# A change to a kernel

A Trainium2 kernel in raw Bass. Each change is traced through the code before it is run; then its result is given, and at the end why.

## The inputs

From the reference program:

~~~python
kernel_name = 'mk_prb_d1_jaxref_r8_654f49'
~~~

The reference program's inputs, by name, type and shape:

~~~text
L0_attn_x: float32 [2, 1024, 128]
L0_attn_Wq: float32 [128, 128]
L0_attn_Wk: float32 [128, 128]
L0_attn_Wv: float32 [128, 128]
L0_attn_Wo: float32 [128, 128]
L0_attn_lambda_q1: float32 [8]
L0_attn_lambda_k1: float32 [8]
L0_attn_lambda_q2: float32 [8]
L0_attn_lambda_k2: float32 [8]
L0_ffn_W1: float32 [128, 32]
L0_ffn_b1: float32 [32]
L0_ffn_W2: float32 [32, 8]
L0_ffn_b2: float32 [8]
L0_ffn_Wa: float32 [8, 128, 512]
L0_ffn_Wb: float32 [8, 512, 128]
~~~

## The kernel

This version passes the check below. Parts that the changes do not touch are left out, as marked.

~~~python
from contextlib import ExitStack
import math
import numpy as np
import concourse.bass as bass
from concourse import mybir
ALU = mybir.AluOpType
ACT = mybir.ActivationFunctionType
F32 = mybir.dt.float32
F32R = mybir.dt.float32r
I32 = mybir.dt.int32
AX = mybir.AxisListType
P = 128
BATCH, SEQ = 2, 1024
TOKENS = BATCH * SEQ
TILES = TOKENS // P
TB = SEQ // P
BANK = 512
CHUNKS = TOKENS // BANK
CB = SEQ // BANK
HEADS, SUBHEADS, DQ, DV = 8, 16, 8, 16
# ... lines 21 to 25 left out
QUAD = 32
GJ = P // QUAD
GB = SUBHEADS // GJ
GROUPS = BATCH * GB
PROD_ROWS = 3 * DQ
MAX_ROW = PROD_ROWS
ZONES, TOP_K, FF, ROUTER = 8, 3, 512, 32
FC = FF // P
PICKS = TOP_K * BATCH
UZ = CB * FC
UNITS = PICKS * UZ
H_LEAD = 3
H_BUFS = 4
ROT_BUFS = 6
WARM_UP = 30
STEPS = SEQ // BANK * TB
# ... lines 42 to 82 stand in the diff
            return ctx.enter_context(nc.semaphore(name))
        ps = ctx.enter_context(nc.psum_tensor("ps", [P, 8, BANK], F32))
        base = (nc.sbuf_base + 31) // 32 * 32
        ctx.enter_context(nc.sbuf_tensor("arena", [P, ARENA // 4], F32))
        def region(start, *parts):
            at, made = start, []
            for name, shape, dt in parts:
# ... lines 90 to 103 stand in the diff
            ("ss", [P, CHUNKS, QUAD], F32), ("sd", [P, CHUNKS, QUAD], F32), ("sums", [P, CHUNKS], F32), ("pooled", [P, BATCH], F32), ("hid", [ROUTER, BATCH], F32), ("rt", [BATCH, 256], F32),
            ("wbc", [P, PICKS], F32), ("pick", [BATCH, TOP_K], I32), ("lam_p", [DQ, 2], F32), ("lam_e", [P, 2], F32),
            ("lt", [P, 8], F32), ("epsc", [P, 1], F32), ("limit", [P, 1], F32), ("lnt", [P, 2, TB], F32), ("comb", [P, 2 * QUAD], F32),
# ... lines 107 to 117 stand in the diff
        (zT, Vg), r3b = region(
            r2, ("zT", [P, TOKENS], F32), ("Vg", [P, 2, TB, 2, QUAD], F32))
        (wa_raw, wb_raw, waH, waL, wb_f, h, rot), r4 = region(
# ... lines 121 to 123 left out
            ("rot", [P, ROT_BUFS, 2, BANK], F32))
        (E, A, AT, rsum, U), r4b = region(
# ... lines 126 to 132 stand in the diff
        RES = XN
        sq = [V1[:, k * BANK:(k + 1) * BANK] for k in range(2)]
        k_scr = nc.dram_tensor("k_scr", (GROUPS, GJ, PROD_ROWS, SEQ), F32, kind="Internal").ap()
        q_scr = nc.dram_tensor("q_scr", (GROUPS, P, SEQ), F32, kind="Internal").ap()
        def products(th):
            return AT[:, th, :].rearrange("p (k c) -> p k c", c=QUAD)[:, :, 0:DV]
# ... lines 139 to 146 stand in the diff
        xt_done, xh_done, xl_done, id_done = sem("xt_done"), sem("xh_done"), sem("xl_done"), sem("id_done")
        wh_done, w_split = sem("wh_done"), sem("w_split")
        proj_done, rot_done, rope_done, ropeh_done, ropel_done = (
            sem("proj_done"), sem("rot_done"), sem("rope_done"), sem("ropeh_done"), sem("ropel_done"))
        v_done, v_out = sem("v_done"), sem("v_out")
        sums_done, pool_done, hid_ps, hid_sb, logit_ps, negl, expl, wsel, wb_ps, wbc_done = (
            sem("sums_done"), sem("pool_done"), sem("hid_ps"), sem("hid_sb"), sem("logit_ps"),
            sem("negl"), sem("expl"), sem("wsel"), sem("wb_ps"), sem("wbc_done"))
        pick_done = sem("pick_done")
        lam_prod, lam_ps, lam_exp, comb_done = sem("lam_prod"), sem("lam_ps"), sem("lam_exp"), sem("comb_done")
        dch = sem("dch")
# ... lines 158 to 165 stand in the diff
        heads_ps, sq_done, ss_done, std_done, rcp_done, rms_done, an_done, ant_done, o_ps, o_done = (
            sem("heads_ps"), sem("sq_done"), sem("ss_done"), sem("std_done"), sem("rcp_done"), sem("rms_done"),
            sem("an_done"), sem("ant_done"), sem("o_ps"), sem("o_done"))
        block = ctx.enter_context(nc.Block())
        @block.sync
        def _(sp):
# ... lines 172 to 194 stand in the diff
                    for s in places:
                        if kind:
                            dst = k_scr[b * GB:(b + 1) * GB].rearrange("g j (s r) t -> (g j) s r t", r=DQ)[:, s]
# ... lines 198 to 254 stand in the diff
                             RES[:, c * FC:(c + 1) * FC, :]).then_inc(out_done, 16)
            sp.wait_ge(out_done, 16 * CHUNKS)
        @block.gpsimd
# ... lines 258 to 263 stand in the diff
            def wa_zone(e):
                par = e % 2
                pool.wait_ge(raw_in[par], 32 * (e // 2 + 1))
# ... lines 267 to 273 left out
            for m in range(2 * BATCH * CB):
# ... lines 275 to 288 left out
                nc.gpsimd.tensor_tensor(ropeL[:, n % 2, c * BANK:(c + 1) * BANK], rope[:, m % 2, :],
                                        ropeH[:, n % 2, c * BANK:(c + 1) * BANK],
                                        ALU.subtract).then_inc(ropel_done, 1)
# ... lines 292 to 300 stand in the diff
            def v_group(i, par):
                pool.sem_inc(pool_waited, 1)
                nc.gpsimd.tensor_copy(Vg[:, par].rearrange("p a h d -> p (a h d)"),
                                      V1[:, bass.ts(i, TB * 2 * QUAD)]).then_inc(vg_done, 1)
# ... lines 305 to 328 stand in the diff
            act.dma_start(w_in[:], wqkv).then_inc(w_arr, 16)
            act.dma_start(tab[:], tables).then_inc(tab_in, 16)
            act.wait_ge(fills, 1)
# ... lines 332 to 363 left out
            act.wait_ge(negl, 1)
# ... lines 365 to 408 stand in the diff
                    act.wait_ge(ss_done, c - 1)
                nc.scalar.activation(sq[c % 2], ps[:, HEADS_BANK[c], :], ACT.Square).then_inc(sq_done, 1)
            def roots(c, end):
                act.wait_ge(ss_done, end)
                nc.scalar.activation(sd[:, c:end, :], ss[:, c:end, :], ACT.Sqrt, scale=1.0 / DV,
                                     bias=epsc[:, 0:1]).then_inc(std_done, 1)
            def evacuate(a, th):
                act.wait_ge(e_free, 2 + TB * (a + 1))
# ... lines 417 to 425 stand in the diff
                act.wait_ge(o_ps, k + 1)
# ... lines 427 to 429 left out
        def _(dve):
# ... lines 431 to 479 left out
            def wb_zone(e):
                par = e % 2
# ... lines 482 to 488 stand in the diff
                                    negate=True).then_inc(negl, 1)
# ... lines 490 to 508 left out
            place = cst[0:BATCH, C_PLACE:C_PLACE + TOP_K * ZONES].rearrange("b (r e) -> b r e", e=ZONES)
            zone = cst[0:BATCH, C_ZONE:C_ZONE + TOP_K * ZONES].rearrange("b (r e) -> b r e", e=ZONES)
# ... lines 511 to 525 left out
            nc.vector.tensor_copy(wbc[:], ps[:, 7, 64:64 + PICKS]).then_inc(wbc_done, 1)
            dve.wait_ge(wbc_done, 1)
            rotary(5)
# ... lines 529 to 576 stand in the diff
                                                ALU.subtract, ALU.subtract))
# ... lines 578 to 585 left out
            link(nc.vector.tensor_tensor(nlc, nl, cc, ALU.mult))
# ... lines 587 to 601 stand in the diff
                if part < 2:
                    h = slice(part * BANK // 2, (part + 1) * BANK // 2)
                    nc.vector.transpose(AT[:, th, h], A[:, th, h]).then_inc(at_done, 1)
                else:
                    dve.wait_ge(at_done, 2 * a + 2)
                    nc.vector.reciprocal(rsum[:, th, :],
                                         AT[:, th, :].rearrange("p (k c) -> p k c", c=QUAD)[:, :, DV]).then_inc(rsum_done, 1)
# ... lines 609 to 613 left out
            def square_sums(c):
                dve.wait_ge(sq_done, c + 1)
                nc.vector.tensor_reduce(ss[:, c, :], sq[c % 2].rearrange("p (n v) -> p n v", v=DV), AX.X,
                                        ALU.add).then_inc(ss_done, 1)
# ... lines 618 to 625 left out
            def normalise(c, count):
                nc.vector.scalar_tensor_tensor(
                    X[:, c * FC:(c + 1) * FC, :].rearrange("p n (h v) -> p (n h) v", v=DV),
                    ps[:, HEADS_BANK[c], :].rearrange("p (n v) -> p n v", v=DV), 1.0 - LAMBDA_INIT,
                    sd[:, c, :].unsqueeze(2).broadcast_to([P, QUAD, DV]), ALU.mult, ALU.mult).then_inc(an_done, 1)
# ... lines 631 to 651 stand in the diff
            normalise(1, 2)
# ... lines 653 to 657 left out
        def _(pe):
            mm = nc.tensor.matmul
# ... lines 660 to 672 left out
            def three(o, lh, ll, rh, rl, start, stop):
                mm(o, lh, rh, start=start, stop=False)
                mm(o, lh, rl, start=False, stop=False)
                return mm(o, ll, rh, start=False, stop=stop)
# ... lines 677 to 718 left out
            project(11)
# ... lines 720 to 791 stand in the diff
                    pe.wait_ge(comb_done, 1)
                    pe.wait_ge(slot_read, SLOTS)
                for g in range(GB):
                    a, rows = 2 * (b * GB + g) + th, 2 * QUAD * (g % 2)
                    pe.wait_ge(u_free, 2 + a + 1)
# ... lines 797 to 855 stand in the diff
            def product(c, count):
# ... lines 857 to 873 left out
def shape_constants():
# ... lines 875 to 883 left out
    c[0:BATCH, C_ZONE:C_ONE] = np.tile(np.arange(ZONES), TOP_K)
# ... lines 885 to 925 left out
~~~

## The check

Each version is built for the chip and then run in the instruction-level simulator with its race detector on. The run must end, and the outputs must be finite and agree with the reference within bounds. A version can fail by a data race, a semaphore race, a deadlock, NaN or inf, wrong values, a read of memory that it has not written, or a refusal by the build. The simulator fills memory that was never written with NaN and refuses most reads of bytes that still belong to an earlier tile.

## Change 1, to the kernel above

~~~diff
--- before.py
+++ after.py
@@ -42,41 +42,55 @@
 ALL_STEPS = GROUPS * STEPS
 UG = TB * GJ
 ALL_UNITS = GROUPS * UG
-BEHIND = 4
-LEAD = 24
-LEAD_AT = (4, 5, 6, 7, 8, 9, 10, 11, 12, 13, 14, 15, 16, 17, 18, 20, 21, 22, 24, 25, 26, 28, 29, 30)
-assert len(LEAD_AT) == LEAD
-HALF_SLOTS = 2 * UG // 2 + 1
-PAIR_SLOTS = 4 * HALF_SLOTS
+ALL_PAIRS = ALL_UNITS // 2
+KQ_BUFS = 3
+LEAD_STEPS = tuple(range(3, 22)) + (22, 24, 26, 28) + tuple(range(30, 47, 2))
+LEAD = len(LEAD_STEPS)
 SLOTS = 2 * ALL_UNITS + 2 * GROUPS
+MAX_STEPS = 116
 NB = BANK // QUAD
 HALF_U = NB * DV
-PAIR = 2 * STEPS
-PAIRS = GROUPS // 2
 ARENA = 206 * 1024
 C_ID, C_E0, C_E1, C_SEL, C_TRI, C_PLACE, C_ZONE, C_ONE, C_END = 0, 128, 192, 256, 512, 576, 600, 624, 752
-LEAD_RING, RING, B_PV = (4, 5), (4, 5, 7), 6
-assert PAIR_SLOTS % len(RING) == 0
-def unit_slot(v):
-    return 2 * v + max(0, (v - 2) // (UG // 2))
-LEAD_SLOTS = unit_slot(LEAD)
-HEADS_AT = (21, 22, 29)
+RING, B_PV = (4, 5, 7), 6
+def unit_slot(o):
+    return 2 * o + max(0, (o // 2 - 1) // 8)
+def half_slot(hx):
+    return min(33 * hx + 36, SLOTS - 1)
+def lead_ring(q):
+    if q >= LEAD:
+        return RING
+    n = LEAD_STEPS[q]
+    return (4, 5, 2, 3) if n < 22 else (4, 5) if n < 30 else (4, 5, 0, 1)
+def ring_tables():
+    banks, before, last = [], [], {}
+    for q in range(ALL_PAIRS):
+        extra = (q % 8 == 0 and q > 0) + (q == ALL_PAIRS - 1)
+        for _ in range(4 + extra):
+            bank = min(lead_ring(q), key=lambda b: last.get(b, -1))
+            before.append(last.get(bank))
+            last[bank] = len(banks)
+            banks.append(bank)
+    return banks, before
+SLOT_BANK, SLOT_BEFORE = ring_tables()
+assert len(SLOT_BANK) == SLOTS
+def last_lead_slot(banks):
+    return max(x for x in range(unit_slot(2 * LEAD)) if SLOT_BANK[x] in banks)
+def half_pairs(s):
+    return 2 * LEAD + min(2 * (ALL_PAIRS - LEAD), -(-(s + 1) * 2 * (ALL_PAIRS - LEAD) // MAX_STEPS))
+HEADS_AT = (MAX_STEPS + 2, MAX_STEPS + 3, ALL_STEPS - 3)
+PLACE = (0, 2, 1, 3)
 TAIL_ORDER = (0, 1, 3, 2)
 HEADS_BANK = RING + (0,)
 O_BANK = (1, 2, 3, B_PV)
-def ring_bank(x):
-    return LEAD_RING[x % 2] if x < LEAD_SLOTS else RING[x % 3]
 def proj_bank(k):
     return 4 + (k % 3 if k < 14 else k % 2)
 def back_bank(c):
     return c if c < CHUNKS - 1 else B_PV
-def lead_unit(u):
-    return LEAD_AT.index(u) if u in LEAD_AT else None
-def sum_chunk(u, after):
-    c, rest = divmod(u - (FC - 1) - after, FC)
-    return c if rest == 0 and 0 <= c < CHUNKS else None
-def half_slot(hx):
-    return HALF_SLOTS * hx + UG + 4
+def sum_steps(c):
+    return UZ * TOP_K * (c // CB + 1) - FC * (CB - 1 - c % CB)
+def half_rows(j):
+    return slice(P // 2 * (j // 2), P // 2 * (j // 2 + 1))
 def build(nc, x, wqkv, wo, lam, w1, b1, w2, b2, wa, wb, consts, tables, out):
     with ExitStack() as ctx:
         def sem(name):
@@ -90,14 +104,14 @@
                 made.append(nc.alloc_sbuf_tensor_at(name, shape, dt, offset=base + at))
                 at += (4 * math.prod(shape[1:]) + 31) // 32 * 32
             return made, at
-        (X, cst, wo_in, identR, XN, V1, xnH, xnL, Q, lam_in, w1_in, b1_in, w2_in, b2_in, eps, stats, mv, rstd, shift,
+        (X, cst, wo_in, identR, XN, V1, xnH, xnL, Q, K, lam_in, w1_in, b1_in, w2_in, b2_in, eps, stats, mv, rstd, shift,
          ss, sd, sums, pooled, hid, rt, wbc, pick, lam_p, lam_e, lt, epsc, limit, lnt, comb, part_max, neg_max, maxH, maxL, maxones), r1 = region(
             0,
             ("X", [P, TILES, P], F32), ("cst", [P, C_END], F32), ("wo_in", [P, P], F32),
             ("identR", [P, P], F32R), ("XN", [P, TILES, P], F32),
             ("V", [P, GROUPS * TB * 2 * QUAD], F32),
             ("xnH", [P, TOKENS], F32R), ("xnL", [P, TOKENS], F32R),
-            ("Q", [P, 2, SEQ], F32R),
+            ("Q", [P, KQ_BUFS, SEQ], F32R), ("K", [P, KQ_BUFS, 2, SEQ], F32R),
             ("lam_in", [DQ, 4], F32), ("w1_in", [P, ROUTER], F32), ("b1_in", [ROUTER, 1], F32),
             ("w2_in", [ROUTER, ZONES], F32), ("b2_in", [1, ZONES], F32), ("eps", [P, 1], F32),
             ("stats", [P, TILES, 6], F32), ("mv", [P, TILES, 2], F32), ("rstd", [P, TILES], F32), ("shift", [P, TILES], F32),
@@ -107,11 +121,10 @@
             ("part_max", [P, 2, 16, 2], F32), ("neg_max", [P, 2, 16], F32),
             ("maxH", [16, 2, P], F32R), ("maxL", [16, 2, P], F32R),
             ("maxones", [2, SEQ], F32R))
-        (tab, rope), r2a = region(
+        (tab, rope), r2 = region(
             r1,
             ("tab", [P, 4, SEQ], F32),
             ("rope", [P, 2, BANK], F32))
-        (K,), r2 = region(r1, ("K", [P, 2, GJ, SEQ], F32R))
         (ropeH, ropeL, w_in, wH, wL), r3 = region(
             r2, ("ropeH", [P, 2, SEQ], F32R), ("ropeL", [P, 2, SEQ], F32R),
             ("w_in", [P, 5, P], F32), ("wH", [P, 5, P], F32R), ("wL", [P, 5, P], F32R))
@@ -126,7 +139,7 @@
             r3, ("E", [P, 2, GJ, BANK], F32), ("A", [P, 2, BANK], F32), ("AT", [P, 2, BANK], F32),
             ("rsum", [P, 2, NB], F32),
             ("U", [P, 2 * GROUPS * HALF_U], F32))
-        assert r2a <= r2 and r3b <= r3 and max(r4, r4b) <= ARENA, (ARENA, r1, r2, r3, r4, r4b)
+        assert r3b <= r3 and max(r4, r4b) <= ARENA, (ARENA, r1, r2, r3, r4, r4b)
         V = V1[:].rearrange("p (g t h d) -> p g t h d", g=GROUPS, t=TB, h=2)
         ident = cst[:, C_ID:C_ID + P]
         ones = cst[:, C_ONE:C_ONE + P]
@@ -139,8 +152,9 @@
         x_in = [sem(f"x_in{b}") for b in range(BATCH)]
         c_in, w_arr, s_in, tab_in = sem("c_in"), sem("w_arr"), sem("s_in"), sem("tab_in")
         raw_in = [sem(f"raw_in{i}") for i in range(2)]
-        scr_out, zero_out, ones_in, kq_in, qmax_in, out_done = (
-            sem("scr_out"), sem("zero_out"), sem("ones_in"), sem("kq_in"), sem("qmax_in"), sem("out_done"))
+        scr_out, zero_out, ones_in, qmax_in, out_done = (
+            sem("scr_out"), sem("zero_out"), sem("ones_in"), sem("qmax_in"), sem("out_done"))
+        kq_in = [sem(f"kq_in{i}") for i in range(KQ_BUFS)]
         sp_waited, pool_waited = sem("sp_waited"), sem("pool_waited")
         fills, fills2 = sem("fills"), sem("fills2")
         zeros_done, warm, mv_done, sd_done, shift_done, xn_done, xa_done = sem("zeros_done"), sem("warm"), sem("mv_done"), sem("sd_done"), sem("shift_done"), sem("xn_done"), sem("xa_done")
@@ -158,8 +172,9 @@
         wah_done, wa_split, wb_done = sem("wah_done"), sem("wa_split"), sem("wb_done")
         g1_done, gelu_done, hs_free, z_out, zt_done, res_done = (
             sem("g1_done"), sem("gelu_done"), sem("hs_free"), sem("z_out"), sem("zt_done"), sem("res_done"))
-        slot_made, slot_read, neg_done, maxh_done = (
-            sem("slot_made"), sem("slot_read"), sem("neg_done"), sem("maxh_done"))
+        slot_made = [sem("upper_made"), sem("lower_made")]
+        half_made, slot_read, neg_done, maxh_done = (
+            sem("half_made"), sem("slot_read"), sem("neg_done"), sem("maxh_done"))
         st_done, exp_done, e_free, vg_done, a_out, at_done, rsum_done, u_free = (
             sem("st_done"), sem("exp_done"), sem("e_free"), sem("vg_done"), sem("a_out"),
             sem("at_done"), sem("rsum_done"), sem("u_free"))
@@ -172,23 +187,19 @@
             for b in range(BATCH):
                 sp.dma_start(X[:, b * TB:(b + 1) * TB, :],
                              x[b * SEQ:(b + 1) * SEQ, :].rearrange("(n p) d -> p n d", p=P)).then_inc(x_in[b], 16)
-            def raw_load(e):
-                par = e % 2
-                sp.sem_inc(sp_waited, 1)
-                sp.dma_start(wa_raw[:, par, :], wa[picked[e]]).then_inc(raw_in[par], 16)
-                sp.dma_start(wb_raw[:, par, :], wb[picked[e]]).then_inc(raw_in[par], 16)
-            def raw_next(e):
-                sp.wait_ge(wa_split, e + 1)
-                sp.sem_inc(sp_waited, 1)
-                sp.wait_ge(wb_done, e + 1)
-                raw_load(e + 2)
             for dst, src in ((w1_in, w1), (b1_in, b1), (w2_in, w2), (b2_in, b2), (lam_in, lam), (wo_in, wo)):
                 sp.dma_start(dst[:], src).then_inc(s_in, 16)
             sp.wait_ge(fills2, 1)
             for half in range(2):
                 sp.dma_start(q_scr[half * GB:(half + 1) * GB].rearrange("g (j s r) t -> (g j) s r t", j=GJ, r=DQ)[:, 3],
                              ropeL[:, 1, :].bitcast(F32)).then_inc(zero_out, 16)
-            for n in range(2 * BATCH):
+            sp.wait_ge(fills, 3)
+            for v in range(2):
+                for r in (MAX_ROW, MAX_ROW + 1):
+                    for buf in range(KQ_BUFS):
+                        sp.dma_start(K[QUAD * v + r:P:P // 2, buf, v, :].bitcast(F32),
+                                     maxones[0:2, :].bitcast(F32)).then_inc(ones_in, 16)
+            def scratch(n):
                 b, kind = n // 2, n % 2
                 sp.wait_ge(ropel_done, CB * (n + 1))
                 for part, places in ((ropeH, ((0, 1), (0, 2))[kind]), (ropeL, ((2,), (1,))[kind])):
@@ -198,57 +209,65 @@
                         else:
                             dst = q_scr[b * GB:(b + 1) * GB].rearrange("g (j s r) t -> (g j) s r t", j=GJ, r=DQ)[:, s]
                         sp.dma_start(dst, part[:, n % 2, :].bitcast(F32)).then_inc(scr_out, 16)
-                sp.wait_ge(scr_out, 48 * (n + 1))
-                if n == 0:
-                    sp.wait_ge(pick_done, 2)
-                    picked = [sp.value_load(pick[e % 2:e % 2 + 1, e // 2:e // 2 + 1], min_val=0, max_val=ZONES - 1)
-                              for e in range(PICKS)]
-                    raw_load(0)
-                    raw_load(1)
-                if n == 2:
-                    raw_next(0)
-            sp.wait_ge(zero_out, 32)
-            sp.wait_ge(fills, 3)
-            for par in range(2):
-                for j in range(GJ):
-                    r = QUAD * j + MAX_ROW
-                    sp.dma_start(K[r:r + 2, par, j, :].bitcast(F32), maxones[0:2, :].bitcast(F32)).then_inc(ones_in, 16)
-            def kq_load(i, par):
+            def picked(e):
+                b, place = e // TOP_K, e % TOP_K
+                return sp.value_load(pick[b:b + 1, place:place + 1], min_val=0, max_val=ZONES - 1)
+            def raw_load(e, zone):
+                sp.sem_inc(sp_waited, 1)
+                sp.dma_start(wa_raw[:, e % 2, :], wa[zone]).then_inc(raw_in[e % 2], 16)
+                sp.dma_start(wb_raw[:, e % 2, :], wb[zone]).then_inc(raw_in[e % 2], 16)
+            def raw_next(e):
+                sp.wait_ge(wa_split, e + 1)
+                sp.sem_inc(sp_waited, 1)
+                sp.wait_ge(wb_done, e + 1)
+                raw_load(e + 2, zones[e + 2])
+            def kq_load(i):
                 sp.sem_inc(sp_waited, 1)
                 for j in range(GJ):
-                    sp.dma_start(K[QUAD * j:QUAD * j + PROD_ROWS, par, j, :].bitcast(F32), k_scr[i, j]).then_inc(kq_in, 16)
-                sp.dma_start(Q[:, par, :].bitcast(F32), q_scr[i]).then_inc(kq_in, 16)
+                    sp.dma_start(K[QUAD * j:QUAD * j + PROD_ROWS, i % KQ_BUFS, j % 2, :].bitcast(F32),
+                                 k_scr[i, j]).then_inc(kq_in[i % KQ_BUFS], 16)
+                sp.dma_start(Q[:, i % KQ_BUFS, :].bitcast(F32), q_scr[i]).then_inc(kq_in[i % KQ_BUFS], 16)
+            def max_rows(hx):
+                i, half = hx // 2, hx % 2
+                sp.wait_ge(slot_read, half_slot(hx) + 1)
+                for part, row in ((maxH, MAX_ROW), (maxL, MAX_ROW + 1)):
+                    dst = Q[row:P:QUAD, i % KQ_BUFS, half * BANK:(half + 1) * BANK].bitcast(F32)
+                    sp.dma_start(dst.rearrange("j (t c) -> j t c", c=P), part[:, half, :].bitcast(F32)).then_inc(qmax_in, 16)
+                sp.wait_ge(qmax_in, 32 * (hx + 1))
+                sp.sem_inc(sp_waited, 1)
+            scratch(0)
+            sp.wait_ge(scr_out, 48)
+            scratch(1)
+            sp.wait_ge(pick_done, 2)
+            zones = [picked(0), picked(1)]
+            raw_load(0, zones[0])
+            raw_load(1, zones[1])
+            zones += [picked(e) for e in range(2, PICKS)]
+            sp.wait_ge(zero_out, 32)
+            sp.sem_inc(sp_waited, 1)
+            sp.wait_ge(ones_in, 16 * 4 * KQ_BUFS)
+            sp.sem_inc(sp_waited, 1)
+            sp.wait_ge(scr_out, 48 * 2)
+            for i in range(KQ_BUFS):
+                kq_load(i)
+            raw_next(0)
+            scratch(2)
+            sp.wait_ge(scr_out, 48 * 3)
             raw_next(1)
-            sp.wait_ge(ones_in, 16 * 2 * GJ)
-            kq_load(0, 0)
-            sp.wait_ge(kq_in, 16 * (GJ + 1))
-            kq_load(1, 1)
-            for e in range(2, PICKS - 2):
-                raw_next(e)
-            sp.wait_ge(kq_in, 2 * 16 * (GJ + 1))
-            def max_rows(i, slot, par, half):
-                sp.wait_ge(slot_read, slot + 1)
-                for part, row in ((maxH, MAX_ROW), (maxL, MAX_ROW + 1)):
-                    dst = Q[row:P:QUAD, par, half * BANK:(half + 1) * BANK].bitcast(F32)
-                    sp.dma_start(dst.rearrange("j (t c) -> j t c", c=P), part[:, half, :].bitcast(F32)).then_inc(qmax_in, 16)
-                sp.wait_ge(qmax_in, 32 * (2 * i + half + 1))
-                sp.sem_inc(sp_waited, 1)
-            max_rows(0, half_slot(0), 0, 0)
-            def turn(it, last):
-                for p in range(2):
-                    i = 2 * it + p
-                    slot = [PAIR_SLOTS * it + half_slot(2 * p + k) for k in (1, 2)]
-                    max_rows(i, SLOTS - 1 if last and p else slot[0], p, 1)
-                    if not (last and p):
-                        max_rows(i + 1, slot[1], 1 - p, 0)
-                    if not last:
-                        sp.wait_ge(st_done, 2 * STEPS * (i + 1))
-                        kq_load(i + 2, p)
-                        sp.wait_ge(kq_in, 16 * (GJ + 1) * (i + 3))
-                        sp.sem_inc(sp_waited, 1)
-            with sp.Fori(0, PAIRS - 1) as it:
-                turn(it, False)
-            turn(PAIRS - 1, True)
+            scratch(3)
+            sp.wait_ge(scr_out, 48 * 4)
+            raw_next(2)
+            max_rows(0)
+            raw_next(3)
+            for hx in range(1, 3):
+                max_rows(hx)
+            for i, halves in zip(range(KQ_BUFS, GROUPS), ((3, 4), (5, 6), (7,), (8, 9), (10,))):
+                for hx in halves:
+                    max_rows(hx)
+                sp.wait_ge(st_done, GJ * STEPS * (i - KQ_BUFS + 1))
+                kq_load(i)
+            for hx in range(11, 2 * GROUPS):
+                max_rows(hx)
             for k, c in enumerate(TAIL_ORDER):
                 sp.wait_ge(o_done, k + 1)
                 sp.dma_start(out[c * BANK:(c + 1) * BANK, :].rearrange("(n p) d -> p n d", p=P),
@@ -258,6 +277,8 @@
         def _(pool):
             nc.gpsimd.memset(eps[:], EPS).then_inc(fills, 1)
             nc.gpsimd.memset(ropeL[:, 1, :].bitcast(F32), 0.0).then_inc(fills2, 1)
+            nc.gpsimd.memset(maxones[:].bitcast(F32), 1.0).then_inc(fills, 1)
+            nc.gpsimd.memset(K[:].bitcast(F32), 0.0).then_inc(fills, 1)
             nc.gpsimd.memset(V1[:], 1.0).then_inc(fills2, 1)
             pool.wait_ge(wh_done, 1)
             nc.gpsimd.tensor_tensor(wL[:], w_in[:], wH[:], ALU.subtract).then_inc(w_split, 1)
@@ -292,9 +313,6 @@
                 if m >= 4 and m < 6:
                     wa_zone(m - 4)
             wa_zone(2)
-            pool.wait_ge(ropel_done, 2 * BATCH * CB)
-            nc.gpsimd.memset(K[:].bitcast(F32), 0.0).then_inc(fills, 1)
-            nc.gpsimd.memset(maxones[:].bitcast(F32), 1.0).then_inc(fills, 1)
             for e in range(3, PICKS):
                 wa_zone(e)
             pool.wait_ge(scr_out, 48 * 2 * BATCH)
@@ -305,24 +323,16 @@
             pool.wait_ge(v_out, CHUNKS)
             v_group(0, 0)
             v_group(1, 1)
-            def turn(it, last):
-                for p in range(2):
-                    i = 2 * it + p
-                    for th in range(2):
-                        a = 2 * i + th
-                        if last and a == 2 * GROUPS - 1:
-                            continue
-                        pool.wait_ge(rsum_done, a + 1)
-                        nc.gpsimd.tensor_tensor(
-                            U[:, bass.ts(a, HALF_U)].rearrange("p (k c) -> p k c", c=DV), products(th),
-                            rsum[:, th, :].unsqueeze(2).broadcast_to([P, NB, DV]), ALU.mult).then_inc(u_free, 1)
-                    if not last:
-                        pool.wait_ge(e_free, 2 + STEPS * (i + 1))
-                        v_group(i + 2, p)
             pool.sem_inc(u_free, 2)
-            with pool.Fori(0, PAIRS - 1) as it:
-                turn(it, False)
-            turn(PAIRS - 1, True)
+            for a in range(2 * GROUPS - 1):
+                th = a % 2
+                pool.wait_ge(rsum_done, a + 1)
+                nc.gpsimd.tensor_tensor(
+                    U[:, bass.ts(a, HALF_U)].rearrange("p (k c) -> p k c", c=DV), products(th),
+                    rsum[:, th, :].unsqueeze(2).broadcast_to([P, NB, DV]), ALU.mult).then_inc(u_free, 1)
+                if th and a // 2 + 2 < GROUPS:
+                    pool.wait_ge(e_free, 2 + STEPS * (a // 2 + 1))
+                    v_group(a // 2 + 2, a // 2 % 2)
         @block.scalar
         def _(act):
             act.dma_start(cst[:], consts).then_inc(c_in, 16)
@@ -365,44 +375,28 @@
             nc.scalar.activation(rt[:, 8:16], ps[0:BATCH, 7, 16:16 + ZONES], ACT.Exp, bias=rt[:, 0:1]).then_inc(expl, 1)
             for c in range(2, CHUNKS):
                 values_out(c)
-            def gelu(n, s):
+            def gelu(n):
                 act.wait_ge(g1_done, n + 1)
                 act.wait_ge(hs_free, n + 1)
-                nc.scalar.activation(h[:, s % H_BUFS, :], ps[:, 6 + s % 2, :], ACT.Gelu_apprx_tanh).then_inc(gelu_done, 1)
+                nc.scalar.activation(h[:, n % H_BUFS, :], ps[:, 6 + n % 2, :], ACT.Gelu_apprx_tanh).then_inc(gelu_done, 1)
             def sums_copy(c):
-                act.wait_ge(hs_free, H_BUFS + UNITS - 2 * UZ + FC * (c + 1))
+                act.wait_ge(hs_free, H_BUFS + sum_steps(c))
                 nc.scalar.activation(zT[:, c * BANK:(c + 1) * BANK], ps[:, c, :], ACT.Copy).then_inc(z_out, 1)
-            gelu(0, 0)
-            gelu(1, 1)
-            def gelu_turn(it, last):
-                for s in range(2 * UZ):
-                    if not (last and s + 2 >= 2 * UZ):
-                        gelu(2 * UZ * it + s + 2, s + 2)
-                    if last and sum_chunk(s, 2) is not None:
-                        sums_copy(sum_chunk(s, 2))
-            for it in range(TOP_K - 1):
-                gelu_turn(it, False)
-            act.wait_ge(scr_out, 48 * 2 * BATCH)
-            gelu_turn(TOP_K - 1, True)
+            for n in range(UNITS):
+                gelu(n)
+                for c in range(CHUNKS - 1):
+                    if n == sum_steps(c) + 2:
+                        act.wait_ge(scr_out, 48 * 2 * BATCH)
+                        sums_copy(c)
             nc.scalar.activation(lt[:, 6:7], eps[:], ACT.Exp).then_inc(warm, 1)
             sums_copy(CHUNKS - 1)
             def exps(n, par):
                 for jj in range(2):
-                    act.wait_ge(st_done, 2 * n + jj + 1)
+                    act.wait_ge(st_done, GJ * n + 2 * jj + 2)
                     act.wait_ge(e_free, n + 1)
                     nc.scalar.activation(
                         E[:, par, 2 * jj:2 * jj + 2, :].rearrange("p j t -> p (j t)"),
                         ps[:, 2 * jj:2 * jj + 2, :].rearrange("p j t -> p (j t)"), ACT.Exp).then_inc(exp_done, 1)
-            def turn(it, last):
-                for s in range(1, PAIR + 1):
-                    if not (last and s == PAIR):
-                        exps(PAIR * it + s, s % 2)
-                    if last and s - 1 in HEADS_AT:
-                        squares(HEADS_AT.index(s - 1))
-                    if s % TB == 0:
-                        evacuate(PAIR // TB * it + s // TB - 1, (s // TB - 1) % 2)
-                    if last and s == PAIR:
-                        roots(0, CHUNKS - 1)
             def squares(c):
                 act.wait_ge(heads_ps, c + 1)
                 if c >= 2:
@@ -417,9 +411,14 @@
                 act.wait_ge(u_free, a + 1)
                 nc.scalar.activation(A[:, th, :], ps[:, B_PV, :], ACT.Copy).then_inc(a_out, 1)
             exps(0, 0)
-            with act.Fori(0, PAIRS - 1) as it:
-                turn(it, False)
-            turn(PAIRS - 1, True)
+            for s in range(ALL_STEPS):
+                if s + 1 < ALL_STEPS:
+                    exps(s + 1, (s + 1) % 2)
+                if s in HEADS_AT:
+                    squares(HEADS_AT.index(s))
+                if (s + 1) % TB == 0:
+                    evacuate(s // TB, s // TB % 2)
+            roots(0, CHUNKS - 1)
             squares(CHUNKS - 1)
             roots(CHUNKS - 1, CHUNKS)
             for k, c in enumerate(TAIL_ORDER):
@@ -482,7 +481,7 @@
                 dve.wait_ge(raw_in[par], 32 * (e // 2 + 1))
                 if e >= 2:
                     dve.wait_ge(hs_free, H_BUFS + UZ * (e - 1))
-                w = wbc[:, TOP_K * par + e // 2:TOP_K * par + e // 2 + 1]
+                w = wbc[:, e:e + 1]
                 nc.vector.tensor_scalar(wb_f[:, par, :], wb_raw[:, par, :], w, None, ALU.mult).then_inc(wb_done, 1)
             dve.wait_ge(logit_ps, 1)
             nc.vector.tensor_reduce(rt[:, 0:1], ps[0:BATCH, 7, 16:16 + ZONES], AX.X, ALU.max,
@@ -529,48 +528,38 @@
             wb_zone(0)
             for m in range(6, 8):
                 rotary(m)
-            def reduce_bank(slot, x, half, col, sh):
-                dve.wait_ge(slot_made, slot + 1)
-                nc.vector.tensor_reduce(part_max[:, half, col, sh:sh + 1], ps[:, ring_bank(x), :], AX.X,
-                                        ALU.max).then_inc(slot_read, 1)
-            def max_split(hx, half, slot, x):
-                dve.wait_ge(slot_made, slot + 1)
-                nc.vector.tensor_copy(maxH[:, half, :], ps[0:16, ring_bank(x), 0:P]).then_inc(maxh_done, 1)
+            def reduce_bank(q, sh, u):
+                o = 2 * q + u
+                k, half = o % UG, q // TB % 2
+                col = PLACE[k % GJ] * FC + k // GJ % FC
+                dve.wait_ge(slot_made[u], 2 * q + sh + 1)
+                nc.vector.tensor_reduce(part_max[:, half, col, sh:sh + 1], ps[:, SLOT_BANK[unit_slot(2 * q) + 2 * sh + u], :],
+                                        AX.X, ALU.max).then_inc(slot_read, 1)
+            def max_split(hx):
+                bank = SLOT_BANK[half_slot(hx)]
+                dve.wait_ge(half_made, hx + 1)
+                nc.vector.tensor_copy(maxH[:, hx % 2, :], ps[0:16, bank, 0:P]).then_inc(maxh_done, 1)
                 dve.wait_ge(maxh_done, hx + 1)
-                nc.vector.tensor_tensor(maxL[:, half, :], ps[0:16, ring_bank(x), 0:P], maxH[:, half, :],
+                nc.vector.tensor_tensor(maxL[:, hx % 2, :], ps[0:16, bank, 0:P], maxH[:, hx % 2, :],
                                         ALU.subtract).then_inc(slot_read, 1)
-            def max_unit(it, o, last):
-                if last and 2 * PAIR * it + o >= ALL_UNITS:
-                    return
-                x, k, h = unit_slot(o), o % UG, o // (UG // 2)
-                base = PAIR_SLOTS * it
-                for sh in range(2):
-                    reduce_bank(base + x + sh, x + sh, h % 2, k % GJ * FC + k // GJ % FC, sh)
-                if o % (UG // 2) == UG // 2 - 1:
-                    dve.wait_ge(slot_read, base + x + 2)
-                    nc.vector.tensor_reduce(neg_max[:, h % 2, :], part_max[:, h % 2, :, :], AX.X, ALU.max,
+            def half_pair(q, sh):
+                for u in range(2):
+                    reduce_bank(q, sh, u)
+                if sh and q % TB == TB - 1:
+                    hx = q // TB
+                    dve.wait_ge(slot_read, unit_slot(2 * q) + 4)
+                    nc.vector.tensor_reduce(neg_max[:, hx % 2, :], part_max[:, hx % 2, :, :], AX.X, ALU.max,
                                             negate=True).then_inc(neg_done, 1)
-                if o % (UG // 2) == 1 and h:
-                    max_split(4 * it + h - 1, (h - 1) % 2, base + half_slot(h - 1), half_slot(h - 1))
-                if last and 2 * PAIR * it + o == ALL_UNITS - 1:
-                    max_split(2 * GROUPS - 1, 1, SLOTS - 1, SLOTS - 1)
+                if sh and q % TB == 0 and q:
+                    max_split(q // TB - 1)
+                if sh and q == ALL_PAIRS - 1:
+                    max_split(2 * GROUPS - 1)
             def residual(c):
                 r = slice(c * FC, (c + 1) * FC)
                 dve.wait_ge(zt_done, c + 1)
                 nc.vector.tensor_tensor(RES[:, r, :].rearrange("p n d -> p (n d)"), ps[:, back_bank(c), :],
                                         X[:, r, :].rearrange("p n d -> p (n d)"),
                                         ALU.add).then_inc(res_done if c < CHUNKS - 1 else a_out, 1)
-            def ffn_turn(it, lead, last):
-                for s in range(2 * UZ):
-                    if s == FC:
-                        wb_zone(2 * it + 1)
-                    if s == UZ + FC and not last:
-                        wb_zone(2 * it + 2)
-                    if lead and lead_unit(2 * UZ * last + s - 2) is not None:
-                        max_unit(0, lead_unit(2 * UZ * last + s - 2), False)
-                    if last and sum_chunk(s, 6) is not None:
-                        residual(sum_chunk(s, 6))
-            ffn_turn(0, False, False)
             dve.wait_ge(lam_exp, 1)
             nl, ab, cc, c2, nlc = (lt[:, k:k + 1] for k in range(5))
             link(nc.vector.scalar_tensor_tensor(nl, lam_e[:, 1:2], LAMBDA_INIT, lam_e[:, 0:1],
@@ -587,15 +576,17 @@
             link(nc.vector.tensor_scalar(comb[:], cst[:, C_E0:C_E0 + 2 * QUAD], cc, None, ALU.mult))
             nc.vector.scalar_tensor_tensor(comb[:], cst[:, C_E1:C_E1 + 2 * QUAD], nlc, comb[:],
                                            ALU.mult, ALU.add).then_inc(comb_done, 1)
-            ffn_turn(TOP_K - 2, True, False)
-            ffn_turn(TOP_K - 1, True, True)
-            for u in range(4 * UZ - 2, 4 * UZ):
-                if lead_unit(u) is not None:
-                    max_unit(0, lead_unit(u), False)
-            for c in range(2, CHUNKS):
+            for n in range(UNITS):
+                if n in LEAD_STEPS:
+                    for sh in range(2):
+                        half_pair(LEAD_STEPS.index(n), sh)
+                if n % UZ == 2 and n // UZ + 1 < PICKS:
+                    wb_zone(n // UZ + 1)
+                for c in range(CB):
+                    if n == sum_steps(c) + 4:
+                        residual(c)
+            for c in range(CB, CHUNKS):
                 residual(c)
-            for v in range(LEAD, LEAD + 2 * BEHIND):
-                max_unit(0, v, False)
             def query_rows(a, th, part):
                 if part == 0:
                     dve.wait_ge(a_out, a + 2)
@@ -631,21 +622,17 @@
                 dve.wait_ge(an_done, count)
                 nc.vector.transpose(zT[:, c * BANK:(c + 1) * BANK],
                                     X[:, c * FC:(c + 1) * FC, :].rearrange("p n d -> p (n d)")).then_inc(ant_done, 1)
-            def turn(it, last):
-                for s in range(PAIR):
-                    for u in range(2):
-                        max_unit(it, LEAD + 2 * BEHIND + 2 * s + u, last)
-                    half = s // TB
-                    if last and s == HEADS_AT[0] - BEHIND:
-                        square_sums(0)
-                        square_sums(1)
-                    if last and s == PAIR - BEHIND:
-                        square_sums(2)
-                    if 0 <= s % TB - (TB - BEHIND) < 3:
-                        query_rows(PAIR // TB * it + half, half % 2, s % TB - (TB - BEHIND))
-            with dve.Fori(0, PAIRS - 1) as it:
-                turn(it, False)
-            turn(PAIRS - 1, True)
+            for s in range(ALL_STEPS):
+                for hp in range(half_pairs(s - 1), half_pairs(s)):
+                    half_pair(hp // 2, hp % 2)
+                if s >= TB and s % TB < 3:
+                    query_rows(s // TB - 1, (s // TB - 1) % 2, s % TB)
+                if s == HEADS_AT[1] + 2:
+                    square_sums(0)
+                    square_sums(1)
+            square_sums(2)
+            for part in range(3):
+                query_rows(2 * GROUPS - 1, 1, part)
             normalise_last()
             shares(0, CHUNKS - 1)
             normalise(0, 1)
@@ -720,72 +707,64 @@
             project(12)
             pe.wait_ge(v_out, CHUNKS)
             pe.wait_ge(id_done, 1)
-            for c in range(CHUNKS):
-                t = slice(c * BANK, (c + 1) * BANK)
-                mm(ps[:, c, :], identR[:], xnH[:, t], start=True, stop=False, skip_group_check=True)
-                last = mm(ps[:, c, :], identR[:], xnL[:, t], start=False, stop=False, skip_group_check=True)
-            last.then_inc(hs_free, H_BUFS)
-            def first(s, par):
-                c, f = CB * par + s % UZ // FC, s % FC
+            def start_sums(b):
+                for c in range(b * CB, (b + 1) * CB):
+                    t = slice(c * BANK, (c + 1) * BANK)
+                    mm(ps[:, c, :], identR[:], xnH[:, t], start=True, stop=False, skip_group_check=True)
+                    last = mm(ps[:, c, :], identR[:], xnL[:, t], start=False, stop=False, skip_group_check=True)
+                return last
+            start_sums(0).then_inc(hs_free, H_BUFS)
+            def chunk(n):
+                return CB * (n // (UZ * TOP_K)) + n % UZ // FC
+            def first(n):
+                c, f, par = chunk(n), n % FC, n // UZ % 2
                 t = slice(c * BANK, (c + 1) * BANK)
                 f = slice(f * P, (f + 1) * P)
-                three(ps[:, 6 + s % 2, :], waH[:, par, f], waL[:, par, f], xnH[:, t], xnL[:, t],
+                three(ps[:, 6 + n % 2, :], waH[:, par, f], waL[:, par, f], xnH[:, t], xnL[:, t],
                       True, True).then_inc(g1_done, 1)
-            def second(s, par, end):
-                c, f, buf = CB * par + s % UZ // FC, s % FC, s % H_BUFS
-                fs = slice(f * P, (f + 1) * P)
-                mm(ps[:, c, :], wb_f[:, par, fs], h[:, buf, :], start=False, stop=end and f == FC - 1,
+            def second(n):
+                f = n % FC
+                end = n // UZ % TOP_K == TOP_K - 1 and f == FC - 1
+                mm(ps[:, chunk(n), :], wb_f[:, n // UZ % 2, f * P:(f + 1) * P], h[:, n % H_BUFS, :], start=False, stop=end,
                    skip_group_check=True).then_inc(hs_free, 1)
             for k in range(13, 16):
                 project(k)
             pe.wait_ge(rot_done, 12)
             pe.wait_ge(wa_split, 1)
-            first(0, 0)
+            first(0)
             pe.wait_ge(wbc_done, 1)
-            first(1, 0)
+            first(1)
             pe.wait_ge(gelu_done, 1)
-            first(2, 0)
-            def ffn_turn(it, lead, last):
-                for s in range(2 * UZ):
-                    n, a = 2 * UZ * it + s, s + H_LEAD
-                    if not (last and a >= 2 * UZ):
-                        if a % UZ == 0:
-                            pe.wait_ge(wa_split, 2 * it + a // UZ + 1)
-                        pe.wait_ge(gelu_done, n + H_LEAD - 1)
-                        first(a % (2 * UZ), a // UZ % 2)
-                    if s % UZ == 0:
-                        pe.wait_ge(wb_done, 2 * it + s // UZ + 1)
-                    pe.wait_ge(gelu_done, n + 1)
-                    second(s, s // UZ, last and s >= UZ)
-                    if lead and lead_unit(2 * UZ * last + s) is not None:
-                        for sh in range(2):
-                            max_slot(0, lead_unit(2 * UZ * last + s), sh, False)
-                    if last and sum_chunk(s, 3) is not None:
-                        back(sum_chunk(s, 3))
+            first(2)
             def back(c):
                 pe.wait_ge(z_out, c + 1)
                 for k in range(FC):
                     last = nc.tensor.transpose(ps[:, back_bank(c), k * P:(k + 1) * P],
                                                zT[:, (c * FC + k) * P:(c * FC + k + 1) * P], ident)
                 last.then_inc(zt_done, 1)
-            def half_transpose(hx, half, slot, x):
+            def ring_free(x):
+                if SLOT_BEFORE[x] is not None:
+                    pe.wait_ge(slot_read, SLOT_BEFORE[x] + 1)
+            def half_transpose(hx):
+                x = half_slot(hx)
+                if hx >= 2:
+                    pe.wait_ge(qmax_in, 32 * (hx - 1))
                 pe.wait_ge(neg_done, hx + 1)
-                pe.wait_ge(slot_read, slot - (1 if x < LEAD_SLOTS else 2))
-                nc.tensor.transpose(ps[0:16, ring_bank(x), 0:P], neg_max[:, half, :], ident).then_inc(slot_made, 1)
-            def max_slot(it, o, sh, last):
-                if last and 2 * PAIR * it + o >= ALL_UNITS:
-                    return
-                x, k, g, h = unit_slot(o), o % UG, o // UG, o // (UG // 2)
-                base = PAIR_SLOTS * it
+                ring_free(x)
+                nc.tensor.transpose(ps[0:16, SLOT_BANK[x], 0:P], neg_max[:, hx % 2, :], ident).then_inc(half_made, 1)
+            def pair_slot(q, sh, u):
+                o = 2 * q + u
+                x, k, g = unit_slot(2 * q) + 2 * sh + u, o % UG, o // UG
+                j = PLACE[k % GJ]
+                rows = half_rows(j)
                 if k == 0 and sh == 0:
-                    pe.wait_ge(kq_in, 16 * (GJ + 1) * (2 * it + g + 1))
-                back_to = 1 if x < LEAD_SLOTS else 2
-                if x + sh > back_to:
-                    pe.wait_ge(slot_read, base + x + sh - back_to)
-                mm(ps[:, ring_bank(x + sh), :], Q[:, g % 2, k // GJ * P:(k // GJ + 1) * P],
-                   K[:, g % 2, k % GJ, sh * BANK:(sh + 1) * BANK], start=True, stop=True).then_inc(slot_made, 1)
-                if o % (UG // 2) == 1 and h and sh:
-                    half_transpose(4 * it + h - 1, (h - 1) % 2, base + half_slot(h - 1), half_slot(h - 1))
+                    pe.wait_ge(kq_in[g % KQ_BUFS], 16 * (GJ + 1) * (g // KQ_BUFS + 1))
+                ring_free(x)
+                mm(ps[:, SLOT_BANK[x], :], Q[rows, g % KQ_BUFS, k // GJ * P:(k // GJ + 1) * P],
+                   K[rows, g % KQ_BUFS, j % 2, sh * BANK:(sh + 1) * BANK],
+                   start=True, stop=True).then_inc(slot_made[u], 1)
+                if u and sh and q % TB == 0 and q:
+                    half_transpose(q // TB - 1)
             def heads_sum(c):
                 b, th = c // CB, c % CB
                 if c == 0:
@@ -797,59 +776,84 @@
                     o = ps[rows:rows + 2 * QUAD, HEADS_BANK[c], :].rearrange("p (k r c) -> p k r c", r=2, c=DV)
                     last = mm(o[:, :, g // 2, :], comb[:], U[:, a * HALF_U:(a + 1) * HALF_U], start=True, stop=True)
                 last.then_inc(heads_ps, 1)
-            def scores(s, par, jj):
-                th, st = s // TB, s % TB
-                for j in (2 * jj, 2 * jj + 1):
-                    last = mm(ps[:, j, :], K[:, par, j, st * P:(st + 1) * P], Q[:, par, th * BANK:(th + 1) * BANK],
-                              start=True, stop=True)
-                last.then_inc(st_done, 1)
+            def score(n, k):
+                g, th, st, j = n // STEPS, n // TB % 2, n % TB, PLACE[k]
+                rows, buf = half_rows(j), g % KQ_BUFS
+                mm(ps[:, k, :], K[rows, buf, j % 2, st * P:(st + 1) * P], Q[rows, buf, th * BANK:(th + 1) * BANK],
+                   start=True, stop=True).then_inc(st_done, 1)
             def probs_v(s, par):
                 st = s % TB
-                for j in range(GJ):
-                    last = mm(ps[QUAD * j:QUAD * (j + 1), B_PV, :], Vg[:, par, st, j // 2, :], E[:, s % 2, j, :],
+                for k in range(GJ):
+                    j = PLACE[k]
+                    last = mm(ps[QUAD * j:QUAD * (j + 1), B_PV, :], Vg[:, par, st, j // 2, :], E[:, s % 2, k, :],
                               start=(st == 0), stop=(st == TB - 1), skip_group_check=True)
                 last.then_inc(e_free, 1)
-            ffn_turn(0, False, False)
-            ffn_turn(TOP_K - 2, True, False)
-            ffn_turn(TOP_K - 1, True, True)
+            for n in range(UNITS):
+                if n == UZ * TOP_K:
+                    pe.wait_ge(slot_read, last_lead_slot((2, 3)) + 1)
+                    start_sums(1)
+                a = n + H_LEAD
+                if a < UNITS:
+                    if a % UZ == 0:
+                        pe.wait_ge(wa_split, a // UZ + 1)
+                    pe.wait_ge(gelu_done, n + H_LEAD - 1)
+                    first(a)
+                if n == LEAD_STEPS[0]:
+                    pe.wait_ge(rot_done, 4 * BATCH * CB)
+                if n in LEAD_STEPS:
+                    if lead_ring(LEAD_STEPS.index(n))[-1] == 1:
+                        pe.wait_ge(res_done, CB)
+                    for sh in range(2):
+                        for u in range(2):
+                            pair_slot(LEAD_STEPS.index(n), sh, u)
+                if n % UZ == 0:
+                    pe.wait_ge(wb_done, n // UZ + 1)
+                pe.wait_ge(gelu_done, n + 1)
+                second(n)
+                for c in range(CHUNKS - 1):
+                    if n == sum_steps(c) + 2:
+                        back(c)
             pe.wait_ge(qmax_in, 32)
-            pe.wait_ge(res_done, 2)
+            pe.wait_ge(slot_read, last_lead_slot((0, 1)) + 1)
             pe.sem_inc(e_free, 2)
-            scores(0, 0, 0)
+            score(0, 0)
+            score(0, 1)
             pe.wait_ge(z_out, CHUNKS)
             pe.wait_ge(res_done, CHUNKS - 1)
-            scores(0, 0, 1)
+            score(0, 2)
+            score(0, 3)
             pe.wait_ge(gelu_done, UNITS)
             back(CHUNKS - 1)
-            pe.wait_ge(slot_read, LEAD_SLOTS)
-            def turn(it, last):
-                for s in range(PAIR):
-                    n, p = PAIR * it + s, s // STEPS
-                    nxt = s + 1
-                    ahead = not (last and nxt == PAIR)
-                    o = LEAD + 2 * s
-                    for jj in range(2):
-                        max_slot(it, o, jj, last)
-                        if ahead:
-                            if jj == 0 and nxt % TB == 0:
-                                pe.wait_ge(qmax_in, 32 * (4 * it + nxt // TB + 1))
-                            pe.wait_ge(exp_done, 2 * n + jj + 1)
-                            scores(nxt % STEPS, (nxt // STEPS) % 2, jj)
-                    for sh in range(2):
-                        max_slot(it, o + 1, sh, last)
-                    if last and 2 * PAIR * it + o == ALL_UNITS:
-                        half_transpose(2 * GROUPS - 1, 1, SLOTS - 1, SLOTS - 1)
-                    if last and s in HEADS_AT:
-                        heads_sum(HEADS_AT.index(s))
-                    if s % STEPS == 0:
-                        pe.wait_ge(vg_done, 2 * it + p + 1)
-                    if s % TB == 0:
-                        pe.wait_ge(a_out, PAIR // TB * it + s // TB + 1)
-                    pe.wait_ge(exp_done, 2 * n + 2)
-                    probs_v(s % STEPS, p)
-            with pe.Fori(0, PAIRS - 1) as it:
-                turn(it, False)
-            turn(PAIRS - 1, True)
+            for s in range(ALL_STEPS):
+                nxt = s + 1
+                made = [(hp // 2, hp % 2) for hp in range(half_pairs(s - 1), half_pairs(s))]
+                if made:
+                    pair_slot(*made[0], 0)
+                if nxt < ALL_STEPS:
+                    if nxt % TB == 0:
+                        pe.wait_ge(qmax_in, 32 * (nxt // TB + 1))
+                    pe.wait_ge(exp_done, 2 * s + 1)
+                    score(nxt, 1)
+                    score(nxt, 0)
+                if made:
+                    pair_slot(*made[0], 1)
+                if nxt < ALL_STEPS:
+                    pe.wait_ge(exp_done, 2 * s + 2)
+                    score(nxt, 2)
+                    score(nxt, 3)
+                for q, sh in made[1:]:
+                    for u in range(2):
+                        pair_slot(q, sh, u)
+                if s == MAX_STEPS:
+                    half_transpose(2 * GROUPS - 1)
+                if s in HEADS_AT:
+                    heads_sum(HEADS_AT.index(s))
+                if s % STEPS == 0:
+                    pe.wait_ge(vg_done, s // STEPS + 1)
+                if s % TB == 0:
+                    pe.wait_ge(a_out, s // TB + 1)
+                pe.wait_ge(exp_done, 2 * s + 2)
+                probs_v(s % STEPS, s // STEPS % 2)
             def residual(c):
                 mm(ps[:, O_BANK[c], :], ident, RES[:, c * FC:(c + 1) * FC, :].rearrange("p n d -> p (n d)"),
                    start=True, stop=False, skip_group_check=True)
~~~

### Trace

1. Hunks in order.
 - Constants: `LEAD_STEPS` (19+4+9 = 32 pairs), `KQ_BUFS = 3`, `ring_tables` building `SLOT_BANK`/`SLOT_BEFORE`, `sum_steps`, `half_rows`, `PLACE`, `HEADS_AT` = 118, 119, 125.
 - Arena: K moves out of the `tab` overlay into the first region; Q and K get three buffers, and K holds two variants instead of four.
 - Semaphores: `kq_in` per buffer, `slot_made` split in two, `half_made` added.
 - SP: scratch, raw loads, K/Q loads and max rows reordered and unrolled.
 - Pool: K and `maxones` filled early; loop unrolled.
 - ACT, DVE and PE: FFN picks ordered by batch, lead pairs, score matmuls on 64 rows, `st_done` now counted per matmul.

2. Does the arena fit? With GROUPS = 8, the first region has X, XN and V 32768, cst 3008, wo_in/identR 1024, xnH/xnL 16384, Q 12288, K 24576, maxones 4096, maxH/maxL 2048 and small parts 4000: 100192. `tab` and `rope` bring r2 to 120672, and the rope/weight parts bring r3 to 144736. E, A, AT, rsum and U add 41088, giving r4b = 185824. The FFN buffers lie partly in omitted lines; the printed limit is 210944.

3. Is every K byte written? Pool clears all of K, and `sp.wait_ge(fills, 3)` covers `eps`, `maxones` and K. For v=0 the ones go to partitions 24 and 88, for v=1 to 56 and 120. Products for j go to rows 32j in variant j%2: 0, 64 in variant 0 and 32, 96 in variant 1. A 64-row slice by `half_rows(j)` holds one nonzero head block. DMA count 2·2·3 = 12 matches `16 * 4 * KQ_BUFS`. Q rows 24..31 come from the zeroed `q_scr` part, so the max pass adds zero. Closed.

4. Slot numbering. `unit_slot(16)` = 32, its pair takes 32..35, and half slot 0 is 36; pair 9 starts at 37. Middle: pair 64 starts at 256+7 = 263, half 7 is 33·7+36 = 267. Last: pair 127 starts at 508+15 = 523, half 15 is min(531, 527) = 527. The total 512+15+1 = 528 equals SLOTS. DVE reads in the same order, so `slot_read` = index+1 holds, and `ring_free` waits exactly for the previous user.

5. Lead banks. Lead pairs before n=22 use 4, 5, 2, 3. PE has waited `v_out, CHUNKS`, and at n=3 waits `rot_done` 16. Is bank 2 clear before batch-1 sums at n=24? `pe.wait_ge(slot_read, last_lead_slot((2, 3)) + 1)` closes it. Banks 0/1 return at n=30 behind `res_done, CB`; DVE makes residual(1) at n=28 after back(1) at PE n=26, so no cycle. Score banks 0/1 wait for `last_lead_slot((0, 1))`; banks 2/3 wait `z_out` 4 and `res_done` 3. Bank 7 enters the ring after `gelu_done, UNITS`.

6. FFN order. UZ = 8, UNITS = 48. `chunk(n)` gives chunk 0 last at n=19, chunk 1 at 23, chunk 2 at 43, chunk 3 at 47; `sum_steps` = 20, 24, 44, 48. `hs_free` starts at 4 and second(n) raises it, so each copy waits for its final sum. Pick e uses `pick[e//3, e%3]` and `wbc[:, e:e+1]`; the old index `TOP_K * par + e // 2` shows the batch-major layout, so weights agree.

7. Could SP, DVE and PE lock in the FFN? SP loads zones 0 and 1, then groups 0..2 after `scr_out` 96, before `raw_next(0)`. `raw_next(1)` needs wb_done 2, made by DVE at n=2, before the first lead reduction. `raw_next(2)` needs wb_zone(2) at n=10 using raw_load(2), already issued. max_rows(0) needs slot 36, from pair 8 at n=11. `raw_next(3)` needs wb_zone(3) at n=18, whose raw_load(3) came from `raw_next(1)`. Loads 4 and 5 precede n=26 and n=34. ACT's `scr_out` 192 at n=22 depends on scratch(3), behind wb_done 2 only. It closes.

8. The attention loop. 192 half pairs spread over 116 steps. Group 3 first appears at s=19; its load needs max_rows(4) (pair 40, s=10) and st_done 64 (s=14). Group 5 begins at s=58; it needs st_done 192 (s=46). Group 7 begins at s=96; it needs st_done 320 (s=78) and max_rows(10) (s=68). Scores at nxt=88 need max_rows(11), whose half is made near s=77 and which SP reaches after s=78. The final half transpose is at s=116, before nxt=120 needs it. `half_transpose(hx)` waits `32 * (hx - 1)`, protecting `maxH[:, hx % 2]`.

9. Does DVE block that loop? At s=8m+8 it handles half pairs, then waits for a_out. ACT produces it after exps(8m+8), whose scores PE issued at step 8m+7. At DVE step 115 max_split(15) waits for PE s=116, which needs no later DVE work. Squares 0 and 1 (ACT s=118, 119) precede DVE's sums at s=121, and square 2 at 125 waits only ss_done 1. The last `a_out` wait, 17, is served by evacuate(15) before `roots`. No cycle.

10. Row tiles. Scores use upper rows for k=0, 2 and lower rows for k=1, 3. Can two tiles write one bank at once? Each k has its own bank, and ring banks are reused only after `slot_read`. probs_v uses full rows into quadrants, with `j = PLACE[k]` matching E index k and `Vg[..., j // 2]`. No collision.

11. Can `st_done >= 4n+2` be met by score(n,2) instead of score(n,1)? PE issues 1, 0, a slot, then 2, gated by `exp_done, 2 * s + 2`, which concerns the previous step. The guard is matmul completion order: the Trainium skill's page "TensorE: Matmul & The Clock Gate" says matmuls start and end in program order, even across tiles. On that rule 4n+2 means 0 and 1 are done. `slot_made` is split by row half while `st_done` is not; if the detector ordered the halves separately this wait would be exposed. The stated rule closes it, with that as remaining doubt.

12. Overlays and column mapping. zT and Vg lie over ropeH/ropeL and both wait `scr_out` 192. E lies over the old weight buffers; ACT has observed all `g1_done`, and e_free is raised after the FFN. `col = PLACE*4 + t` matches the `j (t c)` destination. kq_load(i) reuses a buffer after all 64 scores of group i-3.

13. Weighing: no certain fault was found. The riskiest access is the exponential's read of banks 0/1 under the shared `st_done`, closed by in-order matmul completion. The main alternative is a semaphore race there. The forecast is a pass.

Verdict before the run: it passes the check (chance of passing: 70 in 100).

### Result

The version passed the check.

## Why change 1 passed

A near version failed with a semaphore race:

~~~text
SemaphoreRace: PE (I-3311) waits for semaphore $111 kq_in >= 80, which can be met by SP (I-221) (incremented it to 16), SP (I-222) (incremented it to 32), SP (I-223) (incremented it to 48), SP (I-224) (incremented it to 64), SP (I-225) (incremented it to 80) and also by SP (I-233) (incremented it to 176), SP (I-234) (incremented it to 192), SP (I-235) (incremented it to 208), SP (I-236) (incremented it to 224), SP (I-237) (incremented it to 240): on hardware the wait may pass after either.
~~~

From that version to this one:

~~~diff
--- before.py
+++ after.py
@@ -153,6 +153,7 @@
         c_in, w_arr, s_in, tab_in = sem("c_in"), sem("w_arr"), sem("s_in"), sem("tab_in")
         raw_in = [sem(f"raw_in{i}") for i in range(2)]
-        scr_out, zero_out, ones_in, kq_in, qmax_in, out_done = (
-            sem("scr_out"), sem("zero_out"), sem("ones_in"), sem("kq_in"), sem("qmax_in"), sem("out_done"))
+        scr_out, zero_out, ones_in, qmax_in, out_done = (
+            sem("scr_out"), sem("zero_out"), sem("ones_in"), sem("qmax_in"), sem("out_done"))
+        kq_in = [sem(f"kq_in{i}") for i in range(KQ_BUFS)]
         sp_waited, pool_waited = sem("sp_waited"), sem("pool_waited")
         fills, fills2 = sem("fills"), sem("fills2")
@@ -225,6 +226,6 @@
                 for j in range(GJ):
                     sp.dma_start(K[QUAD * j:QUAD * j + PROD_ROWS, i % KQ_BUFS, j % 2, :].bitcast(F32),
-                                 k_scr[i, j]).then_inc(kq_in, 16)
-                sp.dma_start(Q[:, i % KQ_BUFS, :].bitcast(F32), q_scr[i]).then_inc(kq_in, 16)
+                                 k_scr[i, j]).then_inc(kq_in[i % KQ_BUFS], 16)
+                sp.dma_start(Q[:, i % KQ_BUFS, :].bitcast(F32), q_scr[i]).then_inc(kq_in[i % KQ_BUFS], 16)
             def max_rows(hx):
                 i, half = hx // 2, hx % 2
@@ -758,5 +759,5 @@
                 rows = half_rows(j)
                 if k == 0 and sh == 0:
-                    pe.wait_ge(kq_in, 16 * (GJ + 1) * (g + 1))
+                    pe.wait_ge(kq_in[g % KQ_BUFS], 16 * (GJ + 1) * (g // KQ_BUFS + 1))
                 ring_free(x)
                 mm(ps[:, SLOT_BANK[x], :], Q[rows, g % KQ_BUFS, k // GJ * P:(k // GJ + 1) * P],
~~~

The tight place is three K/Q loads in flight at once. `for i in range(KQ_BUFS): kq_load(i)` issues groups 0, 1 and 2 with no wait between them, each as five DMAs of 16. The old kernel waited `sp.wait_ge(kq_in, 16 * (GJ + 1))` before its second load.

The line that keeps it right is `kq_in = [sem(f"kq_in{i}") for i in range(KQ_BUFS)]`, used by both `kq_load` and the PE wait. For group 0, `kq_in[0]` can reach 80 only through that load's own five DMAs.

The near version kept one `kq_in`. Its message says PE's wait for 80 can be met by SP I-221 to I-225 (the first load) and also by I-233 to I-237 (up to 240, so the third). The message decides that case. The Trainium skill's DMA page gives the same rule: one semaphore per in-flight slot, because loads complete independently.

Reuse of one semaphore is ordered as well. `kq_load(3)` adds to `kq_in[0]` only after `sp.wait_ge(st_done, GJ * STEPS * (i - KQ_BUFS + 1))`, 64 for i = 3. PE issues those scores after it has passed the wait for 80. Group 3 then waits for 160, the full count of both loads. A chip run of either version is not run.

The trace in hindsight. Step 13 forecast a pass on step 11's in-order completion of score matmuls, a real but different risk. The kq_in sharing, which the near version shows to be the deciding one, was only listed in step 1; steps 8 and 12 supplied the reuse order (`st_done` 64, 192, 320) without tying it to the semaphore.

Step 7 is false in "behind wb_done 2 only": `raw_next(1)` also waits `wa_split` 2, and `scratch(3)` waits `ropel_done` 8. Step 9 is false in "waits only ss_done 1": `squares(2)` also waits `heads_ps` 3. Neither makes a cycle. Step 3 names only half of the ones rows: the loop over `(MAX_ROW, MAX_ROW + 1)` also fills partitions 25 and 89 for v=0 and 57 and 121 for v=1, which its count of 12 DMAs includes.

The pass settles step 11's doubt about the checker for this program. The FFN buffer extent in step 2 rested on left-out lines; the build's acceptance settles it.

To carry over. When a change puts several DMA loads in flight where a wait used to separate them, and a wait counts only some of them, check that each buffer has its own semaphore, and that the next load on that semaphore is issued only after the earlier wait has provably passed, or after the increments which that wait counts have provably arrived.
